# A change to a kernel

A Trainium2 kernel in Tile for eight cores. Each change is traced through the code before it is run; then its result is given, and at the end why.

## The inputs

From the reference program:

~~~python
kernel_name = 'mk_conv_preact_d2_conv_nchw64_r2_66e8d2'
~~~

The reference program's inputs, by name, type and shape, before any split over the cores:

~~~text
x: bfloat16 [16, 32, 64, 64]
L0_conv_w: bfloat16 [32, 32, 3, 3]
L0_conv_b: bfloat16 [32]
L0_conv_w_child: bfloat16 [32, 32, 3, 3]
L0_conv_b_child: bfloat16 [32]
L0_conv_gate: bfloat16 [1]
L1_conv_dictionary: bfloat16 [512, 256]
~~~

## The kernel

This version passes the check below. Parts that the changes do not touch are left out, as marked.

~~~python
import numpy as np
import concourse.tile as tile
from concourse import bass, mybir
from concourse.alu_op_type import AluOpType as A
from concourse.libnrt import PhysicalAddress, get_dma_mask_from_physical, logical_to_physical_core_id
ACT = mybir.ActivationFunctionType
F32 = mybir.dt.float32
BF = mybir.dt.bfloat16
FR = mybir.dt.float32r
X = mybir.AxisListType.X
KMAX = 5
DEPS = 1e-5
def input_shard_spec():
    return {"x": (("core_a", "core_b", "hbm"), None, None, None)}
def _phys(logical, node_id_4):
    return logical_to_physical_core_id(logical, node_id_4, trn_type="TRN2")
def _mask(src, dst):
    return get_dma_mask_from_physical(src, dst)
def _consts():
    p = np.arange(128)
    ident = np.eye(128, dtype=np.float32)
    mean4 = (p[:, None] % 32 == p[None, :] % 32).astype(np.float32) * 0.25
    m32 = (p[:, None] % 32 == np.arange(32)[None, :]).astype(np.float32)
    return np.ascontiguousarray(np.concatenate([ident, mean4, m32], axis=1))
class Plan:
    GAP = {"DD": 0.13, "PP": 0.0, "AA": 0.1, "GG": 0.1, "DP": 0.28, "AP": 0.18, "DA": 0.15, "AD": 0.16}
    WINDOW = 0.08
    def __init__(self):
        self.tasks, self.lead = {}, {}
    def add(self, name, engine, dur, deps, fn, lead=0.0):
        self.lead[name] = lead
        assert name not in self.tasks and all(d in self.tasks for d in deps), (name, deps)
        self.tasks[name] = (engine, dur, tuple(deps), fn)
    def gap(self, a, b):
        return self.GAP.get(a + b, 0.2)
    def emit(self, filler=None):
        names = list(self.tasks)
        tail = {}
        for nm_ in reversed(names):
            tail.setdefault(nm_, 0.0)
            engine, dur, deps, _ = self.tasks[nm_]
            for d in deps:
                de = self.tasks[d][0]
                step = tail[nm_] + (min(dur) if isinstance(dur, tuple) else dur) + self.gap(de[0], engine[0])
                tail[d] = max(tail.get(d, 0.0), step)
        free = {"D": 0.0, "P": 0.9, "A": 0.0, "G": 0.0}
        end, where, left = {}, {}, set(names)
        while left:
            options = []
            for nm_ in left:
                engine, dur, deps, _ = self.tasks[nm_]
                if any(d in left for d in deps):
                    continue
                durs = dur if isinstance(dur, tuple) else (dur,)
                best = None
                for e, du in zip(engine, durs):
                    start = max([free[e]] + [end[d] + self.gap(where[d], e) for d in deps])
                    if best is None or start + du < best[0] + best[2]:
                        best = (start, e, du)
                options.append((best, nm_))
            first = min(o[0][0] for o in options)
            near = [o for o in options if o[0][0] <= first + self.WINDOW]
            (start, e, du), nm_ = max(near, key=lambda o: (tail[o[1]] + self.lead[o[1]], o[1]))
            if e == "P" and filler:
                while start - free["P"] > 0.16 and filler(end, free["P"]):
                    free["P"] += 0.131
            self.tasks[nm_][3](e) if len(self.tasks[nm_][0]) > 1 else self.tasks[nm_][3]()
            free[e] = end[nm_] = start + du
            where[nm_] = e
            left.remove(nm_)
def kernel(tc: tile.TileContext, ins: dict, outs: list) -> None:
    nc = tc.nc
    V, S, P, T = nc.vector, nc.scalar, nc.gpsimd, nc.tensor
    x = ins["x"]
    out = outs[0]
    table = nc.inline_tensor(_consts())
    ties = nc.inline_tensor((1.0 - np.arange(256) * 2.0**-22).astype(np.float32)[None])
    from contextlib import ExitStack
    with ExitStack() as es:
        cst = es.enter_context(tc.sbuf_pool(name="cst", bufs=1))
        pp = es.enter_context(tc.psum_pool(name="pp", bufs=1))
        def bank(i, dtype=F32):
            return pp.tile([128, 512 if dtype == F32 else 1024], dtype, name=f"bank{i}", tag=f"bank{i}", bufs=1)
        Hb = {(0, t): bank(t) for t in range(2)}
        xr = [cst.tile([128, 16, 64], BF, name=f"xr{n}") for n in range(2)]
        w0 = cst.tile([128, 2, 288], BF, name="w0")
        bb = cst.tile([128, 2], BF, name="bb")
        gt = cst.tile([128, 1], BF, name="gt")
        ct = cst.tile([128, 288], F32, name="ct")
        dr = cst.tile([128, 4, 256], BF, name="dr")
        nm = [cst.tile([128, 2, 256], F32, name=f"nm{n}") for n in range(2)]
        def load_w(eng, i, nm_):
            eng.dma_start(out=w0[:, i, :], in_=ins[nm_][:].rearrange("o c a b -> o (c a b)")
                          .unsqueeze(0).to_broadcast([4, 32, 288]))
        def load_x(eng, n):
            src = x[n]
            eng.dma_start(out=xr[n][:].rearrange("p a b -> p (a b)"),
                          in_=bass.AP(src.tensor, src.offset, [[64, 4], [256, 512], [1, 64]]))
# ... lines 99 to 109 left out
        ident = ct[:, 0:128]
        mean4 = ct[:, 128:256]
        m32 = ct[:, 256:288]
        x1 = [cst.tile([128, 16, 64], F32, name=f"x1_{n}") for n in range(2)]
        z = [cst.tile([128, 2, 4, 4, 32], FR, name=f"z{n}") for n in range(2)]
        Dn = cst.tile([128, 4, 256], FR, name="Dn")
        DT = cst.tile([128, 2, 4, 4, 32], BF, name="DT")
        Ghi = cst.tile([128, 2, 256], BF, name="Ghi")
        Glo = cst.tile([128, 2, 256], BF, name="Glo")
        with ExitStack() as es2:
            st = es2.enter_context(tc.sbuf_pool(name="st", bufs=1))
            py = [[bank(2 + 2 * n + h)[:].rearrange("p (a b) -> p a b", a=8) for h in range(2)] for n in range(2)]
            wz = st.tile([128, 512], BF, name="wz")
            V.memset(wz[:], 0.0)
            epsb = cst.tile([128, 1], F32, name="epsb")
            V.memset(epsb[:], 1e-5)
            ones1 = cst.tile([128, 128], F32, name="ones1")
            V.memset(ones1[:], 1.0)
            dummy = st.tile([128, 1], F32, name="dummy")
            S.activation(dummy[:], epsb[:], ACT.Sigmoid)
            Wx = st.tile([128, 2, 3, 4, 32], FR, name="Wx")
            W = st.tile([128, 3, 4, 32], FR, name="W3")
            V.memset(W[:].bitcast(F32), 0.0)
            V.memset(Wx[:].bitcast(F32), 0.0)
            xn = [st.tile([128, 18, 68], FR, name=f"xn{n}") for n in range(2)]
# ... lines 135 to 140 left out
            def warm(count):
                for _ in range(count):
                    T.matmul(pw, wz[:, 0:128], wz[:], start=True, stop=True)
            bs = {k: st.tile([128, 2, 6], F32, name=f"bs{k}") for k in ("a0", "a1", "b0", "b1")}
            aff = {}
            def stats(k, h):
                n = int(k[1])
                src = xr[n][:, 8 * h:8 * h + 8, :] if k[0] == "a" else py[n][h]
                V.bn_stats(out=bs[k][:, h, :], in_=src.rearrange("p a b -> p (a b)"))
            def aggr(k):
                mv = st.tile([128, 2], F32, name="mv_" + k)
                V.bn_aggr(out=mv[:], in_=bs[k][:].rearrange("p a b -> p (a b)"))
                aff[k] = [mv]
            def second(k):
                mv = aff[k][0]
                V.scalar_tensor_tensor(out=mv[:, 1:2], in0=mv[:, 0:1], scalar=mv[:, 0:1], in1=mv[:, 1:2],
                                       op0=A.mult, op1=A.add)
            def gather4(k):
                pm = bank(2 if k == "b1" else 6)[:, 0:2]
                T.matmul(pm, mean4, aff[k][0][:], start=True, stop=True)
                aff[k].append(pm)
            def var_a(k):
                ms = st.tile([128, 2], F32, name="ms_" + k)
                V.tensor_copy(ms[:], aff[k][1])
                aff[k].append(ms)
            def var_b(k):
                ms = aff[k][2]
                nv = st.tile([128, 1], F32, name="nv_" + k)
                V.scalar_tensor_tensor(out=nv[:], in0=ms[:, 0:1], scalar=ms[:, 0:1], in1=ms[:, 1:2],
                                       op0=A.mult, op1=A.subtract)
                aff[k].append(nv)
            def var_c(k):
                ve = st.tile([128, 1], F32, name="ve_" + k)
                V.tensor_scalar(out=ve[:], in0=aff[k][3][:], scalar1=-1.0, scalar2=0.0, op0=A.mult, op1=A.max)
                S.activation(ve[:], ve[:], ACT.Sqrt, bias=epsb[:])
                aff[k].append(ve)
            def rstd(k):
                rs = st.tile([128, 1], F32, name="rs_" + k)
                V.reciprocal(out=rs[:], in_=aff[k][4][:])
                aff[k].append(rs)
            def shift(k):
                nb = st.tile([128, 1], F32, name="nb_" + k)
                V.scalar_tensor_tensor(out=nb[:], in0=aff[k][2][:, 0:1], scalar=-1.0, in1=aff[k][5][:],
                                       op0=A.mult, op1=A.mult)
                aff[k].append(nb)
            def norm_x(n, eng, lo, hi):
                rs, nb = aff[f"a{n}"][5:7]
                if eng is S:
                    S.activation(xn[n][:, lo + 1:hi + 1, 2:66], xr[n][:, lo:hi, :], ACT.Identity, bias=nb[:], scale=rs[:])
                else:
                    V.tensor_scalar(out=xn[n][:, lo + 1:hi + 1, 2:66], in0=xr[n][:, lo:hi, :], scalar1=rs[:],
                                    scalar2=nb[:], op0=A.mult, op1=A.add)
            def norm_z(n, h, t):
                rs, nb = aff[f"b{n}"][5:7]
                src = py[n][h].rearrange("p (g t a) (b j) -> p t g (a b) j", g=2, t=2, j=4)[:, t]
                dst = z[n][:, t, :, 2 * h:2 * h + 2].rearrange("p j g r -> p g r j")
                if h == 0:
                    S.activation(dst, src, ACT.Identity, bias=nb[:], scale=rs[:])
                else:
                    V.tensor_scalar(out=dst, in0=src, scalar1=rs[:], scalar2=nb[:], op0=A.mult, op1=A.add)
            def conv_x(n, h):
                T.matmul(py[n][h], identb[:], xr[n][:, 8 * h:8 * h + 8, :], start=True, stop=False)
            def conv_mats(n, h, which):
                for m in which:
                    if m < 3:
                        T.matmul(py[n][h], W[:, m].rearrange("p a b -> p (a b)"),
                                 xn[n][:, 8 * h + 1:8 * h + 9, 1 + m:65 + m], start=False, stop=False)
                    else:
                        i, dx = (m - 3) % 2, (m - 3) // 2
                        T.matmul(py[n][h], Wx[:, i, dx].rearrange("p a b -> p (a b)"),
                                 xn[n][:, 8 * h + 2 * i:8 * h + 8 + 2 * i, 1 + dx:65 + dx],
                                 start=False, stop=m == 8)
            def correlate(n, t):
                for j in range(4):
                    T.matmul(Hb[n, t][:, 0:256], z[n][:, t, j].rearrange("p g r -> p (g r)"),
                             Dn[:, j, :], start=j == 0, stop=j == 3, skip_group_check=True)
            beff = st.tile([128, 1], F32, name="beff")
            def evacuate(n, h):
                S.activation(x1[n][:, 8 * h:8 * h + 8, :], py[n][h], ACT.Identity, bias=beff[:])
            order = tc.manual_schedule(engines={
                mybir.EngineType.PE, mybir.EngineType.DVE, mybir.EngineType.Activation, mybir.EngineType.Pool})
            order.__enter__()
            wsum = st.tile([128, 2], F32, name="wsum")
            V.tensor_reduce(out=wsum[:, 0:1], in_=w0[:, 0, :], op=A.add, axis=X, apply_absolute_value=True)
            wab = st.tile([128, 288], BF, name="wab")
            S.activation(wab[:], w0[:, 1, :], ACT.Abs, accum_out=wsum[:, 1:2])
            sg = st.tile([128, 1], F32, name="sg")
            S.activation(sg[:], gt[:], ACT.Sigmoid)
            S.activation(dummy[:], epsb[:], ACT.Sqrt)
            onesr = st.tile([128, 2], FR, name="onesr")
            S.copy(onesr[:], ones1[:, 0:2])
            dsq = st.tile([128, 4, 256], FR, name="dsq")
            S.activation(dsq[:].rearrange("p a b -> p (a b)"), dr[:].rearrange("p a b -> p (a b)"), ACT.Square)
            identb = cst.tile([128, 128], BF, name="identb")
            P.tensor_copy(identb[:], ident)
            identr = cst.tile([128, 128], FR, name="identr")
# ... lines 237 to 240 left out
            sc = st.tile([128, 2], F32, name="sc")
            hs = st.tile([128, 2], F32, name="hs")
            nhs = st.tile([128, 2], F32, name="nhs")
# ... lines 244 to 248 left out
            tn = [st.tile([128, 288], BF, name=f"tn{i}") for i in range(2)]
            tq = [st.tile([128, 288], BF, name=f"tq{i}") for i in range(2)]
            def below(i):
                V.tensor_scalar(out=tn[i][:], in0=w0[:, i, :], scalar1=nhs[:, i:i + 1], scalar2=None, op0=A.is_lt)
            def ternary(i):
                V.scalar_tensor_tensor(out=tq[i][:], in0=w0[:, i, :], scalar=hs[:, i:i + 1], in1=tn[i][:],
                                       op0=A.is_gt, op1=A.subtract)
            below(1)
            aggr("a0")
            sc2 = st.tile([128, 1], F32, name="sc2")
            V.tensor_tensor(out=sc2[:], in0=sc[:, 1:2], in1=sg[:], op=A.mult)
            below(0)
            second("a0")
            conv_x(0, 0)
            conv_x(0, 1)
            gather4("a0")
            ternary(1)
            wc = st.tile([128, 288], F32, name="wc")
            S.activation(wc[:], tq[1][:], ACT.Copy, scale=sc2[:])
            ternary(0)
            var_a("a0")
            var_b("a0")
            var_c("a0")
            we = st.tile([128, 3, 3, 32], F32, name="we")
            V.scalar_tensor_tensor(out=we[:].rearrange("p a b c -> p (a b) c").rearrange("p t c -> p c t"),
                                   in0=tq[0][:].rearrange("p (c t) -> p c t", t=9), scalar=sc[:, 0:1],
                                   in1=wc[:].rearrange("p (c t) -> p c t", t=9), op0=A.mult, op1=A.add)
            rstd("a0")
            wt = st.tile([128, 3, 3, 32], F32, name="wt")
            for dy in (1, 0, 2):
                V.transpose(wt[:, 2 - dy].rearrange("p a b -> p (a b)"), we[:, dy].rearrange("p a b -> p (a b)"))
            shift("a0")
            warm(3)
            pn = bank(6)[:, 0:4].rearrange("p (a b) -> p a b", a=2)
            for c in range(2):
                for j in range(4):
                    T.matmul(pn[:, c, :], dsq[:, j, 128 * c:128 * c + 128], onesr[:],
                             start=(c == 0 and j == 0), stop=j == 3, skip_group_check=True)
            pg = bank(7)[:].rearrange("p (a b) -> p a b", a=2)
            for c in range(2):
                for j in range(4):
                    T.matmul(pg[:, c, :], dr[:, j, 128 * c:128 * c + 128], dr[:, j, :],
                             start=(c == 0 and j == 0), stop=j == 3, skip_group_check=True)
            warm(1)
            for q, eng in ((1, P), (2, S), (3, V), (0, P)):
                sl = slice(32 * q, 32 * q + 32)
                lo, hi = max(q - 1, 0), min(q + 1, 3)
                (eng.copy if eng is S else eng.tensor_copy)(
                    W[sl, :, lo:hi + 1, :], wt[sl, lo + 1 - q:hi + 2 - q].rearrange("p y x c -> p x y c"))
            P.tensor_copy(Wx[96:128, 0, :, 0, :], wt[96:128, 2])
            P.tensor_copy(Wx[0:32, 1, :, 3, :], wt[0:32, 0])
            norm_x(0, V, 0, 5)
            norm_x(0, S, 5, 9)
            nrm = st.tile([128, 2], F32, name="nrm")
            S.activation(nrm[:], pn[:, :, 0], ACT.Sqrt)
            norm_x(0, V, 9, 13)
            norm_x(0, S, 13, 16)
            conv_mats(0, 0, range(4))
            stats("a1", 0)
            stats("a1", 1)
            V.tensor_scalar(out=nrm[:], in0=nrm[:], scalar1=1e-10, scalar2=None, op0=A.add)
            aggr("a1")
            inv = st.tile([128, 2], F32, name="inv")
            V.reciprocal(out=inv[:], in_=nrm[:])
            second("a1")
            di = [st.tile([128, 128], F32, name=f"di{c}") for c in range(2)]
            for c in range(2):
                V.tensor_scalar(out=di[c][:], in0=ident, scalar1=inv[:, c:c + 1], scalar2=None, op0=A.mult)
            gather4("a1")
            conv_mats(0, 0, range(4, 6))
            pi_ = bank(6)[:, 0:256].rearrange("p (a b) -> p a b", a=2)
            for c in range(2):
                T.matmul(pi_[:, c, :], ones1[:], di[c][:], start=True, stop=True)
            conv_mats(0, 0, range(6, 9))
            conv_mats(0, 1, range(9))
            var_a("a1")
            invb = st.tile([128, 256], F32, name="invb")
            S.copy(invb[:], pi_.rearrange("p a b -> p (a b)"))
            for j in range(4):
                P.tensor_tensor(out=Dn[:, j, :], in0=dr[:, j, :], in1=invb[:], op=A.mult)
            var_b("a1")
            var_c("a1")
            stats("b0", 0)
            rstd("a1")
            shift("a1")
            V.scalar_tensor_tensor(out=beff[:], in0=bb[:, 1:2], scalar=sg[:], in1=bb[:, 0:1], op0=A.mult, op1=A.add)
            evacuate(0, 0)
            norm_x(1, V, 0, 9)
            norm_x(1, S, 9, 16)
            evacuate(0, 1)
            conv_x(1, 0)
            conv_mats(1, 0, range(4))
            stats("b0", 1)
            aggr("b0")
            second("b0")
            Gf = st.tile([128, 2, 256], F32, name="Gf")
            eb = st.tile([128, 128], BF, name="eb")
            P.tensor_scalar(out=eb[:], in0=ident, scalar1=DEPS, scalar2=None, op0=A.mult)
            def gram(c):
                V.scalar_tensor_tensor(out=Gf[:, c, :], in0=pg[:, c, :], scalar=inv[:, c:c + 1], in1=invb[:],
                                       op0=A.mult, op1=A.mult)
            gram(0)
            gather4("b0")
            conv_mats(1, 0, range(4, 9))
            conv_x(1, 1)
            conv_mats(1, 1, range(1))
            var_a("b0")
            var_b("b0")
            var_c("b0")
            gram(1)
            rstd("b0")
            shift("b0")
            om = es2.enter_context(tc.sbuf_pool(name="om", bufs=1))
            sig = [[om.tile([128, 2, 256], BF, name=f"sig{n}{k}") for k in range(KMAX)] for n in range(2)]
            At = [[om.tile([128, 2, 2, 128], BF, name=f"At{n}{k}") for k in range(KMAX)] for n in range(2)]
            GA = [om.tile([128, 2, 2, 6, 128], BF, name=f"GA{n}") for n in range(2)]
            GR = [[om.tile([128, 2, 256], FR, name=f"GR{n}{k}") for k in range(KMAX - 2)] for n in range(2)]
            mx = [om.tile([128, 2, KMAX], F32, name=f"mx{n}") for n in range(2)]
            PX = [om.tile([128, 2, KMAX, KMAX], F32, name=f"PX{n}") for n in range(2)]
            dgs = [[[om.tile([128, 128], FR, name=f"dg{n}{t}{j}") for j in range(KMAX - 2)] for t in range(2)]
                   for n in range(2)]
            dgb = [[[om.tile([128, 128], BF, name=f"db{n}{t}{j}") for j in range(KMAX)] for t in range(2)]
                   for n in range(2)]
            cf = [om.tile([128, 2, 2, 128], BF, name=f"cf{n}") for n in range(2)]
            ob = [cst.tile([128, 4, 4, 64], BF, name=f"ob{n}") for n in range(2)]
            one, two = (7, 4), (6, 5)
            for n in range(2):
                P.memset(PX[n][:], -1.0)
                P.memset(PX[n][:, :, 0, :], 0.0)
            plan = Plan()
            add = plan.add
            def glo():
                P.tensor_tensor(out=Glo[:], in0=Gf[:], in1=Ghi[:], op=A.subtract)
                for c in range(2):
                    P.tensor_tensor(out=Glo[:, c, 128 * c:128 * c + 128], in0=Glo[:, c, 128 * c:128 * c + 128],
                                    in1=eb[:], op=A.add)
            def root(k):
                ve = st.tile([128, 1], F32, name="ve_" + k)
                V.tensor_scalar(out=ve[:], in0=aff[k][3][:], scalar1=-1.0, scalar2=0.0, op0=A.mult, op1=A.max)
                aff[k].append(ve)
            def open_h1(t):
                Hb[1, t] = bank(2 + t)
                correlate(1, t)
            for t in range(2):
                for h in range(2):
                    plan.add(f"z0{h}{t}", "AD"[h], 0.45, (), lambda h=h, t=t: norm_z(0, h, t), lead=20.0)
                plan.add(f"cor0{t}", "P", 0.53, (f"z00{t}", f"z01{t}"), lambda t=t: correlate(0, t), lead=20.0)
            add("ghi", "A", 0.52, (), lambda: S.copy(Ghi[:], Gf[:]))
            add("glo", "G", 2.0, ("ghi",), glo)
            add("conv11a", "P", 1.05, (), lambda: conv_mats(1, 1, range(1, 5)))
            add("conv11", "P", 1.05, ("conv11a",), lambda: conv_mats(1, 1, range(5, 9)))
            add("stat10", "D", 0.6, (), lambda: stats("b1", 0))
            add("stat11", "D", 0.6, ("conv11",), lambda: stats("b1", 1))
            add("aggr1", "D", 0.08, ("stat10", "stat11"), lambda: aggr("b1"))
            add("second1", "D", 0.13, ("aggr1",), lambda: second("b1"))
            add("mean1", "P", 0.1, ("second1",), lambda: gather4("b1"))
            add("vara1", "D", 0.07, ("mean1",), lambda: var_a("b1"))
            add("varb1", "D", 0.07, ("vara1",), lambda: var_b("b1"))
            add("varc1", "D", 0.07, ("varb1",), lambda: root("b1"))
            add("root1", "A", 0.19, ("varc1",), lambda: S.activation(aff["b1"][4][:], aff["b1"][4][:], ACT.Sqrt,
                                                                      bias=epsb[:]))
            add("rstd1", "D", 0.08, ("root1",), lambda: rstd("b1"))
            add("shift1", "D", 0.07, ("rstd1",), lambda: shift("b1"))
            for h in range(2):
                add(f"evac1{h}", "A", 0.57, ("conv11",) if h else (), lambda h=h: evacuate(1, h))
            for t in range(2):
                for h in range(2):
                    add(f"z1{h}{t}", "AD"[h], 0.45, ("shift1",), lambda h=h, t=t: norm_z(1, h, t))
                add(f"cor1{t}", "P", 0.53, (f"z10{t}", f"z11{t}", "vara1"), lambda t=t: open_h1(t))
            vals = {}
            def correlations_t(n):
                ph = bank(two[n])[:].rearrange("p (c f) -> p c f", c=2)
                for c in range(2):
                    for j in range(4):
                        T.matmul(ph[:, c], Dn[:, j, 128 * c:128 * c + 128],
                                 z[n][:, :, j].rearrange("p t g r -> p t (g r)"),
                                 start=(c == 0 and j == 0), stop=j == 3, skip_group_check=True)
                vals["ph", n] = ph.rearrange("p c (t f) -> p (c t) f", t=2)
            def correlations_hi(n):
                S.copy(GA[n][:, :, :, 0, :].rearrange("p c t f -> p (c t) f"), vals["ph", n])
            def correlations_lo(n):
                V.tensor_tensor(out=GA[n][:, :, :, 5, :].rearrange("p c t f -> p (c t) f"), in0=vals["ph", n],
                                in1=GA[n][:, :, :, 0, :].rearrange("p c t f -> p (c t) f"), op=A.subtract)
            absH = [om.tile([128, 2, 256], F32, name=f"absH{n}") for n in range(2)]
            scr = [om.tile([128, 2, 256], F32, name=f"scr{n}") for n in range(2)]
            def magnitude(n, k, t):
                S.activation(absH[n][:, t, :], Hb[n, t][:, 0:256], ACT.Abs)
            def largest(n, k, t):
                V.tensor_tensor_reduce(out=scr[n][:, t, :], in0=absH[n][:, t, :], in1=nm[n][:, t, :],
                                       op0=A.mult, op1=A.max, scale=1.0, scalar=1e-30,
                                       accum_out=mx[n][:, t, k:k + 1])
            def onehot(n, k, t):
                V.tensor_scalar(out=sig[n][k][:, t, :], in0=scr[n][:, t, :], scalar1=mx[n][:, t, k:k + 1],
                                scalar2=None, op0=A.is_equal)
            def exclude(n, k, t):
                P.tensor_tensor(out=nm[n][:, t, :], in0=nm[n][:, t, :], in1=sig[n][k][:, t, :], op=A.subtract)
            def turn(n, k, t):
                pt = bank((one, two)[t][n], BF)[:, 0:256].rearrange("p (c f) -> p c f", c=2)
                for c in range(2):
                    T.transpose(pt[:, c], sig[n][k][:, t, 128 * c:128 * c + 128], identb[:])
                vals["pt", n, t] = pt
            def turned(n, k, t):
                S.copy(At[n][k][:, :, t, :], vals["pt", n, t])
            def gather(n, k):
                m = k
                a = At[n][k]
                pdg = bank(one[n])[:, 0:64 * (1 + m)].rearrange("p (t j q) -> p t j q", t=2, j=1 + m)
                for t in range(2):
                    for lo in range(2):
                        for c in range(2):
                            for g in range(4):
                                sl = slice(32 * g, 32 * g + 32)
                                js = slice(5, 6) if lo else slice(0, 1 + m)
                                T.matmul(pdg[sl, t, 0:1] if lo else pdg[sl, t], a[:, c, t, sl],
                                         GA[n][:, c, t, js, sl],
                                         start=(t == 0 and c == 0 and lo == 0), stop=(lo == 1 and c == 1),
                                         tile_position=(0, 32 * g), skip_group_check=True)
                vals["pdg", n] = pdg
            def tmp(nm_, n, m, shape):
                return om.tile([128] + shape, F32, name=f"{nm_}{n}", tag=f"{nm_}{n}{m}")
            es_ = [[om.tile([128, 2, KMAX], F32, name=f"e{n}{i}") for i in range(2)] for n in range(2)]
            def mask(n, k):
                mk = vals["mk", n] = tmp("mk", n, k, [2 * (1 + k), 32])
                V.tensor_tensor(out=mk[:], in0=vals["pdg", n].rearrange("p t j q -> p (t j) q"),
                                in1=m32.unsqueeze(1).to_broadcast([128, 2 * (1 + k), 32]), op=A.mult)
            def pick(n, k):
                vals["e", n] = es_[n][k % 2]
                if k == 0:
                    V.tensor_reduce(out=es_[n][0][:, :, 0], in_=vals["mk", n][:], op=A.add, axis=X, negate=True)
                else:
                    r = vals["r", n] = tmp("r", n, k, [2, 1 + k])
                    V.tensor_reduce(out=r[:].rearrange("p t j -> p (t j)"), in_=vals["mk", n][:], op=A.add, axis=X)
            def products(n, k):
                g = vals["r", n][:, :, 1:]
                pr = vals["pr", n] = tmp("pr", n, k, [2, 1 + k, k])
                V.tensor_tensor(out=pr[:], in0=PX[n][:, :, 0:1 + k, 0:k],
                                in1=g.unsqueeze(2).to_broadcast([128, 2, 1 + k, k]), op=A.mult)
            def sums(n, k):
                br = vals["br", n] = tmp("br", n, k, [2, 1 + k])
                V.tensor_reduce(out=br[:], in_=vals["pr", n][:], op=A.add, axis=X)
            def weight(n, k):
                ww = vals["ww", n] = tmp("ww", n, 0, [2, 1])
                g, b = vals["r", n][:, :, 1:], vals["br", n][:, :, 1:]
                if k == 1:
                    V.scalar_tensor_tensor(out=ww[:], in0=g, scalar=-1.0, in1=b, op0=A.mult, op1=A.mult)
                else:
                    gb = tmp("gb", n, k, [2, k])
                    for t in range(2):
                        V.tensor_tensor_reduce(out=gb[:, t], in0=g[:, t], in1=b[:, t], op0=A.mult, op1=A.add,
                                               scale=-1.0, scalar=0.0, accum_out=ww[:, t])
            def residual(n, k):
                hk = vals["hk", n] = tmp("hk", n, 0, [2, 1])
                V.tensor_tensor(out=hk[:], in0=vals["r", n][:, :, 0:1], in1=vals["br", n][:, :, 0:1], op=A.add)
            def norm(n, k):
                nn = vals["nn", n] = tmp("nn", n, 0, [2, 1])
                V.tensor_scalar(out=nn[:], in0=vals["ww", n][:], scalar1=1.0 - DEPS, scalar2=1.0, op0=A.min,
                                op1=A.subtract)
            def newest(n, k):
                V.tensor_tensor(out=vals["e", n][:, :, k:k + 1], in0=vals["hk", n][:], in1=vals["rn", n][:],
                                op=A.mult)
            def others(n, k):
                e = vals["e", n]
                V.tensor_tensor(out=e[:, :, 0:k], in0=vals["br", n][:, :, 1:],
                                in1=e[:, :, k:k + 1].to_broadcast([128, 2, k]), op=A.mult)
            def invert(n, k):
                rn = vals["rn", n] = tmp("rn", n, 0, [2, 1])
                V.reciprocal(out=rn[:], in_=vals["nn", n][:])
# ... lines 516 to 530 left out
            def rows(n, k):
                pgr = vals["pgr", n] = bank(two[n])[:].rearrange("p (t f) -> p t f", t=2)
                for t in range(2):
                    for i, (gg, c2) in enumerate(((Ghi, 0), (Ghi, 1), (Glo, 0), (Glo, 1))):
                        T.matmul(pgr[:, t], At[n][k][:, c2, t, :], gg[:, c2, :], start=(t == 0 and i == 0),
                                 stop=i == 3, skip_group_check=True)
            def rows_out(n, k):
                S.copy(GR[n][k][:], vals["pgr", n])
            def columns(n, k):
                pga = vals["pga", n] = bank(one[n])[:].rearrange("p (c f) -> p c f", c=2)
                for c in range(2):
                    for c2 in range(2):
                        T.matmul(pga[:, c], Ghi[:, c2, 128 * c:128 * c + 128],
                                 At[n][k][:, c2].rearrange("p a b -> p (a b)"),
                                 start=(c == 0 and c2 == 0), stop=c2 == 1, skip_group_check=True)
            def columns_out(n, k):
                S.copy(GA[n][:, :, :, 1 + k, :].rearrange("p c t f -> p (c t) f"),
                       vals["pga", n].rearrange("p c (t f) -> p (c t) f", t=2))
            def diagonal(eng, dst, src, scale):
                if eng == "D":
                    V.tensor_scalar(out=dst, in0=src, scalar1=scale, scalar2=None, op0=A.mult)
                else:
                    S.activation(dst, src, ACT.Copy, scale=scale)
            def step_diag(eng, n, k, t, j):
                diagonal(eng, dgs[n][t][j][:], ident, vals["br", n][:, t, 1 + j:2 + j])
            def project(n, k, t, j):
                T.matmul(vals["pgr", n][:, t], dgs[n][t][j][:], GR[n][j][:, t, :], start=False, stop=True,
                         skip_group_check=True)
            scaled = [[om.tile([128, 256], FR, name=f"scaled{n}{t}") for t in range(2)] for n in range(2)]
            def scale(eng, n, k, t):
                diagonal(eng, scaled[n][t][:], vals["pgr", n][:, t], vals["e", n][:, t, k:k + 1])
            def accumulate(n, k, t):
                T.matmul(Hb[n, t][:, 0:256], identr[:], scaled[n][t][:], start=False, stop=True, skip_group_check=True)
            def final_x(n):
                xg = PX[n][:, :, 0, :]
                V.tensor_tensor(out=xg, in0=xg, in1=vals["e", n][:], op=A.add)
            def final_diag(eng, n, t, j):
                diagonal(eng, dgb[n][t][j][:], identb[:], PX[n][:, t, 0, j:j + 1])
            def coefficients(n, t):
                pc = vals["pc", n, t] = bank((two, one)[t][n])[:, 0:256].rearrange("p (c f) -> p c f", c=2)
                for j in range(KMAX):
                    for c in range(2):
                        T.matmul(pc[:, c, :], sig[n][j][:, t, 128 * c:128 * c + 128], dgb[n][t][j][:],
                                 start=(j == 0 and c == 0), stop=j == KMAX - 1, skip_group_check=True)
            def coefficients_out(n, t):
                S.copy(cf[n][:, :, t, :], vals["pc", n, t])
            def dictionary(c):
                pd = vals["pd", c] = bank((one, two)[c][0], BF)[:, 0:512]
                for j in range(4):
                    T.transpose(pd[:, 128 * j:128 * j + 128], dr[:, j, 128 * c:128 * c + 128], identb[:])
            def dictionary_out(c):
                S.activation(DT[:, c].rearrange("p a b c -> p (a b c)"), vals["pd", c], ACT.Copy, scale=inv[:, c:c + 1])
            on = [[om.tile([128, 4, 32, 4], BF, name=f"on{n}{t}") for t in range(2)] for n in range(2)]
            def reconstruct(n, t):
                po = vals["po", n, t] = bank((two, one)[t][n])[:].rearrange("p (j f) -> p j f", j=4)
                for j in range(4):
                    for c in range(2):
                        T.matmul(po[:, j], DT[:, c, j].rearrange("p a b -> p (a b)"), cf[n][:, c, t, :],
                                 start=(c == 0 and j == 0), stop=c == 1, skip_group_check=True)
            def combine(n, t):
                V.tensor_tensor(out=on[n][t][:],
                                in0=x1[n][:].rearrange("p (g t b) (w j) -> p t g (b w) j", g=4, t=2, j=4)[:, t],
                                in1=vals["po", n, t].rearrange("p j (g f) -> p g f j", g=4), op=A.subtract)
            def regroup(n, t):
                pr = vals["pq", n, t] = bank((two, one)[t][n])[:].rearrange("p (b q w) -> p b q w", b=2, q=4)
                for q in range(4):
                    for g in range(4):
                        T.matmul(pr[32 * g:32 * g + 32, :, q, :], identb[:, 32 * q:32 * q + 32],
                                 on[n][t][:, g].rearrange("p f j -> p (f j)"), start=q == 0, stop=True,
                                 tile_position=(0, 32 * g), skip_group_check=True)
            def store(eng, n, t, b):
                (V.tensor_copy if eng == "D" else S.copy)(ob[n][:, 2 * t + b], vals["pq", n, t][:, b])
            def both(pattern):
                return tuple(pattern + str(t) for t in range(2))
            for n in range(2):
                def add(name, *args, lead=(4.0, 0.0)[n]):
                    first = name[:2] in ("ab", "tt", "eq", "tr", "at", "dg", "ac", "up") and name[4] == "0"
                    plan.add(name, *args, lead=lead + 0.0 * first)
                free2 = () if n == 0 else ("evac11",)
                L = lambda f, *a: (lambda: f(*a))
                F = lambda f, *a: (lambda e: f(e, *a))
                zs = () if n == 0 else ("z100", "z101", "z110", "z111")
                add(f"ct{n}", "P", 1.1, free2 + zs if n else ("z000", "z001", "z010", "z011"), L(correlations_t, n))
                add(f"ch{n}", "A", 0.48, (f"ct{n}",), L(correlations_hi, n))
                add(f"cl{n}", "D", 0.6, (f"ch{n}",), L(correlations_lo, n))
                for k in range(KMAX):
                    u = f"{n}{k}"
                    v = f"{n}{k - 1}"
                    for t in range(2):
                        ready = (f"cor{n}{t}",) if k == 0 else (f"up{v}{t}",)
                        add(f"ab{u}{t}", "A", 0.264, ready + ((f"tt{v}{t}",) if k else ()), L(magnitude, n, k, t))
                        add(f"tt{u}{t}", "D", 0.343, (f"ab{u}{t}",) + ((f"ex{v}{t}",) if k else ()), L(largest, n, k, t))
                        add(f"eq{u}{t}", "D", 0.263, (f"tt{u}{t}",), L(onehot, n, k, t))
                        if k < KMAX - 1:
                            add(f"ex{u}{t}", "G", 0.58, (f"eq{u}{t}",), L(exclude, n, k, t))
                        prior = ()
                        if k == 0:
                            prior = (f"cl{n}",) if t else (("evac10",) if n else ())
                        elif t:
                            prior = both(f"sv{v}")
                        else:
                            prior = (f"co{v}",)
                        add(f"tr{u}{t}", "P", 0.15, (f"eq{u}{t}",) + prior, L(turn, n, k, t))
                        add(f"at{u}{t}", "A", 0.264, (f"tr{u}{t}",), L(turned, n, k, t))
                    add(f"ga{u}", "P", 0.45, both(f"at{u}") + (f"cl{n}",) + ((f"co{v}",) if k else ()), L(gather, n, k))
                    add(f"mk{u}", "D", 0.07 + 0.067 * (1 + k), (f"ga{u}",), L(mask, n, k))
                    pk = ((f"xt{v}",) + (both(f"up{v}"))) if k else ()
# ... lines 638 to 651 left out
                    add(f"xt{u}", "G", 1.2 if k else 0.15, solved + ((f"rn{u}",) if k else ()), L(extend, n, k))
                    add(f"ro{u}", "P", 1.1, both(f"at{u}") + ("glo",), L(rows, n, k))
                    if k < KMAX - 2:
                        add(f"rw{u}", "A", 0.48, (f"ro{u}",), L(rows_out, n, k))
# ... lines 656 to 683 left out
            def filler(end, now):
                for n in range(2):
                    for k in range(KMAX):
                        if end.get(f"ab{n}{k}0", 99e3) + 0.5 < now and f"up{n}{k}0" not in end:
                            T.matmul(Hb[n, 0][:, 256:512], wz[:, 0:128], wz[:, 0:256], start=False, stop=True,
                                     skip_group_check=True)
                            return True
                return False
            plan.emit(filler)
            order.__exit__(None, None, None)
        ev = [[cst.tile([128, 7, 512], BF, name=f"ev{n}{t}") for t in range(2)] for n in range(2)]
# ... lines 695 to 719 left out
~~~

## The check

Each version is built for the chip and then run in the instruction-level simulator with its race detector on. The run must end, and the outputs must be finite and agree with the reference within bounds. A version can fail by a data race, a semaphore race, a deadlock, NaN or inf, wrong values, a read of memory that it has not written, or a refusal by the build. The simulator fills memory that was never written with NaN and refuses most reads of bytes that still belong to an earlier tile. Tile gives a tile its slot at its first write; tiles of one tag take their slots in the order in which the code first writes them, while other ready work may be reordered; a deadlock over slots is found when the kernel is built.

## Change 1, to the kernel above

~~~diff
--- before.py
+++ after.py
@@ -43,7 +43,7 @@
                 de = self.tasks[d][0]
                 step = tail[nm_] + (min(dur) if isinstance(dur, tuple) else dur) + self.gap(de[0], engine[0])
                 tail[d] = max(tail.get(d, 0.0), step)
-        free = {"D": 0.0, "P": 0.9, "A": 0.0, "G": 0.0}
+        free = {"D": 0.2, "P": 1.2, "A": 0.35, "G": 2.1}
         end, where, left = {}, {}, set(names)
         while left:
             options = []
@@ -156,7 +156,7 @@
                 V.scalar_tensor_tensor(out=mv[:, 1:2], in0=mv[:, 0:1], scalar=mv[:, 0:1], in1=mv[:, 1:2],
                                        op0=A.mult, op1=A.add)
             def gather4(k):
-                pm = bank(2 if k == "b1" else 6)[:, 0:2]
+                pm = Hb[0, 1][:, 0:2] if k == "a1" else bank(2 if k == "b1" else 6)[:, 0:2]
                 T.matmul(pm, mean4, aff[k][0][:], start=True, stop=True)
                 aff[k].append(pm)
             def var_a(k):
@@ -297,67 +297,13 @@
                     W[sl, :, lo:hi + 1, :], wt[sl, lo + 1 - q:hi + 2 - q].rearrange("p y x c -> p x y c"))
             P.tensor_copy(Wx[96:128, 0, :, 0, :], wt[96:128, 2])
             P.tensor_copy(Wx[0:32, 1, :, 3, :], wt[0:32, 0])
-            norm_x(0, V, 0, 5)
-            norm_x(0, S, 5, 9)
             nrm = st.tile([128, 2], F32, name="nrm")
-            S.activation(nrm[:], pn[:, :, 0], ACT.Sqrt)
-            norm_x(0, V, 9, 13)
-            norm_x(0, S, 13, 16)
-            conv_mats(0, 0, range(4))
-            stats("a1", 0)
-            stats("a1", 1)
-            V.tensor_scalar(out=nrm[:], in0=nrm[:], scalar1=1e-10, scalar2=None, op0=A.add)
-            aggr("a1")
             inv = st.tile([128, 2], F32, name="inv")
-            V.reciprocal(out=inv[:], in_=nrm[:])
-            second("a1")
             di = [st.tile([128, 128], F32, name=f"di{c}") for c in range(2)]
-            for c in range(2):
-                V.tensor_scalar(out=di[c][:], in0=ident, scalar1=inv[:, c:c + 1], scalar2=None, op0=A.mult)
-            gather4("a1")
-            conv_mats(0, 0, range(4, 6))
-            pi_ = bank(6)[:, 0:256].rearrange("p (a b) -> p a b", a=2)
-            for c in range(2):
-                T.matmul(pi_[:, c, :], ones1[:], di[c][:], start=True, stop=True)
-            conv_mats(0, 0, range(6, 9))
-            conv_mats(0, 1, range(9))
-            var_a("a1")
             invb = st.tile([128, 256], F32, name="invb")
-            S.copy(invb[:], pi_.rearrange("p a b -> p (a b)"))
-            for j in range(4):
-                P.tensor_tensor(out=Dn[:, j, :], in0=dr[:, j, :], in1=invb[:], op=A.mult)
-            var_b("a1")
-            var_c("a1")
-            stats("b0", 0)
-            rstd("a1")
-            shift("a1")
-            V.scalar_tensor_tensor(out=beff[:], in0=bb[:, 1:2], scalar=sg[:], in1=bb[:, 0:1], op0=A.mult, op1=A.add)
-            evacuate(0, 0)
-            norm_x(1, V, 0, 9)
-            norm_x(1, S, 9, 16)
-            evacuate(0, 1)
-            conv_x(1, 0)
-            conv_mats(1, 0, range(4))
-            stats("b0", 1)
-            aggr("b0")
-            second("b0")
             Gf = st.tile([128, 2, 256], F32, name="Gf")
             eb = st.tile([128, 128], BF, name="eb")
             P.tensor_scalar(out=eb[:], in0=ident, scalar1=DEPS, scalar2=None, op0=A.mult)
-            def gram(c):
-                V.scalar_tensor_tensor(out=Gf[:, c, :], in0=pg[:, c, :], scalar=inv[:, c:c + 1], in1=invb[:],
-                                       op0=A.mult, op1=A.mult)
-            gram(0)
-            gather4("b0")
-            conv_mats(1, 0, range(4, 9))
-            conv_x(1, 1)
-            conv_mats(1, 1, range(1))
-            var_a("b0")
-            var_b("b0")
-            var_c("b0")
-            gram(1)
-            rstd("b0")
-            shift("b0")
             om = es2.enter_context(tc.sbuf_pool(name="om", bufs=1))
             sig = [[om.tile([128, 2, 256], BF, name=f"sig{n}{k}") for k in range(KMAX)] for n in range(2)]
             At = [[om.tile([128, 2, 2, 128], BF, name=f"At{n}{k}") for k in range(KMAX)] for n in range(2)]
@@ -389,32 +335,77 @@
             def open_h1(t):
                 Hb[1, t] = bank(2 + t)
                 correlate(1, t)
+            def gram(c):
+                V.scalar_tensor_tensor(out=Gf[:, c, :], in0=pg[:, c, :], scalar=inv[:, c:c + 1], in1=invb[:],
+                                       op0=A.mult, op1=A.mult)
+            def spread():
+                for c in range(2):
+                    V.tensor_scalar(out=di[c][:], in0=ident, scalar1=inv[:, c:c + 1], scalar2=None, op0=A.mult)
+            def norms():
+                for c in range(2):
+                    T.matmul(Hb[0, 0][:, 128 * c:128 * c + 128], ones1[:], di[c][:], start=c == 0, stop=True,
+                             skip_group_check=True)
+            def normed(eng, j):
+                (V if eng == "D" else P).tensor_tensor(out=Dn[:, j, :], in0=dr[:, j, :], in1=invb[:], op=A.mult)
+            def chain(k, deps, extra=()):
+                add("ag" + k, "D", 0.08, deps, lambda: aggr(k))
+                add("se" + k, "D", 0.13, ("ag" + k,), lambda: second(k))
+                add("me" + k, "P", 0.05, ("se" + k,) + extra, lambda: gather4(k))
+                add("va" + k, "D", 0.07, ("me" + k,), lambda: var_a(k))
+                add("vb" + k, "D", 0.13, ("va" + k,), lambda: var_b(k))
+                add("vc" + k, "D", 0.07, ("vb" + k,), lambda: root(k))
+                add("rt" + k, "A", 0.19, ("vc" + k,), lambda: S.activation(aff[k][4][:], aff[k][4][:], ACT.Sqrt,
+                                                                          bias=epsb[:]))
+                add("rs" + k, "D", 0.08, ("rt" + k,), lambda: rstd(k))
+                add("sh" + k, "D", 0.07, ("rs" + k,), lambda: shift(k))
+            def normalize(n, deps):
+                for i, (lo, hi, e, du) in enumerate(((0, 5, "D", 0.52), (5, 9, "A", 0.49), (9, 13, "D", 0.42),
+                                                     (13, 16, "A", 0.44))):
+                    add(f"nx{n}{i}", e, du, deps, lambda e=e, lo=lo, hi=hi: norm_x(n, V if e == "D" else S, lo, hi))
+            def convolve(n):
+                for h in range(2):
+                    if n:
+                        add(f"c{n}{h}x", "P", 0.26, (), lambda h=h: conv_x(n, h))
+                    need = (f"nx{n}0", f"nx{n}1") if h == 0 else (f"nx{n}1", f"nx{n}2", f"nx{n}3")
+                    for i, r in enumerate((range(3), range(3, 6), range(6, 9))):
+                        need = need + ((f"c{n}{h}x",) if n and i == 0 else ()) + ((f"c{n}{h}{i - 1}",) if i else ())
+                        add(f"c{n}{h}{i}", "P", 0.79, need, lambda h=h, r=r: conv_mats(n, h, r))
+                    add(f"sb{n}{h}", "D", 0.6, (f"c{n}{h}2",), lambda h=h: stats(f"b{n}", h))
+                    add(f"evac{n}{h}", "A", 0.57, (f"c{n}{h}2", "beff"), lambda h=h: evacuate(n, h))
+            add("beff", "D", 0.13, (), lambda: V.scalar_tensor_tensor(
+                out=beff[:], in0=bb[:, 1:2], scalar=sg[:], in1=bb[:, 0:1], op0=A.mult, op1=A.add))
+            normalize(0, ())
+            add("nrm", "A", 0.06, (), lambda: S.activation(nrm[:], pn[:, :, 0], ACT.Sqrt))
+            add("nrm2", "D", 0.07, ("nrm",), lambda: V.tensor_scalar(out=nrm[:], in0=nrm[:], scalar1=1e-10,
+                                                                    scalar2=None, op0=A.add))
+            add("inv", "D", 0.08, ("nrm2",), lambda: V.reciprocal(out=inv[:], in_=nrm[:]))
+            for h in range(2):
+                add(f"sa{h}", "D", 0.6, (), lambda h=h: stats("a1", h))
+            convolve(0)
+            chain("a1", ("sa0", "sa1"))
+            add("di", "D", 0.4, ("inv",), spread)
+            add("inb", "P", 0.27, ("di",), norms)
+            add("invb", "A", 0.264, ("inb",), lambda: S.copy(invb[:], Hb[0, 0][:, 0:256]))
+            for j in range(4):
+                add(f"dn{j}", "GD", (0.625, 0.3), ("invb",), lambda e, j=j: normed(e, j))
+            for c in range(2):
+                add(f"gr{c}", "D", 0.4, ("invb",), lambda c=c: gram(c))
+            add("ghi", "A", 0.52, ("gr0", "gr1"), lambda: S.copy(Ghi[:], Gf[:]))
+            add("glo", "G", 2.0, ("ghi",), glo)
+            normalize(1, ("sha1",))
+            convolve(1)
+            chain("b0", ("sb00", "sb01"), ("nrm",))
+            dn = tuple(f"dn{j}" for j in range(4))
             for t in range(2):
                 for h in range(2):
-                    plan.add(f"z0{h}{t}", "AD"[h], 0.45, (), lambda h=h, t=t: norm_z(0, h, t), lead=20.0)
-                plan.add(f"cor0{t}", "P", 0.53, (f"z00{t}", f"z01{t}"), lambda t=t: correlate(0, t), lead=20.0)
-            add("ghi", "A", 0.52, (), lambda: S.copy(Ghi[:], Gf[:]))
-            add("glo", "G", 2.0, ("ghi",), glo)
-            add("conv11a", "P", 1.05, (), lambda: conv_mats(1, 1, range(1, 5)))
-            add("conv11", "P", 1.05, ("conv11a",), lambda: conv_mats(1, 1, range(5, 9)))
-            add("stat10", "D", 0.6, (), lambda: stats("b1", 0))
-            add("stat11", "D", 0.6, ("conv11",), lambda: stats("b1", 1))
-            add("aggr1", "D", 0.08, ("stat10", "stat11"), lambda: aggr("b1"))
-            add("second1", "D", 0.13, ("aggr1",), lambda: second("b1"))
-            add("mean1", "P", 0.1, ("second1",), lambda: gather4("b1"))
-            add("vara1", "D", 0.07, ("mean1",), lambda: var_a("b1"))
-            add("varb1", "D", 0.07, ("vara1",), lambda: var_b("b1"))
-            add("varc1", "D", 0.07, ("varb1",), lambda: root("b1"))
-            add("root1", "A", 0.19, ("varc1",), lambda: S.activation(aff["b1"][4][:], aff["b1"][4][:], ACT.Sqrt,
-                                                                      bias=epsb[:]))
-            add("rstd1", "D", 0.08, ("root1",), lambda: rstd("b1"))
-            add("shift1", "D", 0.07, ("rstd1",), lambda: shift("b1"))
-            for h in range(2):
-                add(f"evac1{h}", "A", 0.57, ("conv11",) if h else (), lambda h=h: evacuate(1, h))
+                    add(f"z0{h}{t}", "AD"[h], 0.45, ("shb0",), lambda h=h, t=t: norm_z(0, h, t))
+                add(f"cor0{t}", "P", 0.53, (f"z00{t}", f"z01{t}", "invb", "vaa1") + dn, lambda t=t: correlate(0, t))
+            chain("b1", ("sb10", "sb11"), ("evac00",))
             for t in range(2):
                 for h in range(2):
-                    add(f"z1{h}{t}", "AD"[h], 0.45, ("shift1",), lambda h=h, t=t: norm_z(1, h, t))
-                add(f"cor1{t}", "P", 0.53, (f"z10{t}", f"z11{t}", "vara1"), lambda t=t: open_h1(t))
+                    add(f"z1{h}{t}", "AD"[h], 0.45, ("shb1",), lambda h=h, t=t: norm_z(1, h, t))
+                add(f"cor1{t}", "P", 0.53, (f"z10{t}", f"z11{t}", "vab1", "evac00", "evac01") + dn,
+                    lambda t=t: open_h1(t))
             vals = {}
             def correlations_t(n):
                 ph = bank(two[n])[:].rearrange("p (c f) -> p c f", c=2)
@@ -603,14 +594,14 @@
             def both(pattern):
                 return tuple(pattern + str(t) for t in range(2))
             for n in range(2):
-                def add(name, *args, lead=(4.0, 0.0)[n]):
+                def add(name, *args, lead=(5.0, 0.0)[n]):
                     first = name[:2] in ("ab", "tt", "eq", "tr", "at", "dg", "ac", "up") and name[4] == "0"
                     plan.add(name, *args, lead=lead + 0.0 * first)
                 free2 = () if n == 0 else ("evac11",)
                 L = lambda f, *a: (lambda: f(*a))
                 F = lambda f, *a: (lambda e: f(e, *a))
                 zs = () if n == 0 else ("z100", "z101", "z110", "z111")
-                add(f"ct{n}", "P", 1.1, free2 + zs if n else ("z000", "z001", "z010", "z011"), L(correlations_t, n))
+                add(f"ct{n}", "P", 1.1, free2 + zs if n else ("z000", "z001", "z010", "z011", "vab0"), L(correlations_t, n))
                 add(f"ch{n}", "A", 0.48, (f"ct{n}",), L(correlations_hi, n))
                 add(f"cl{n}", "D", 0.6, (f"ch{n}",), L(correlations_lo, n))
                 for k in range(KMAX):
@@ -625,7 +616,7 @@
                             add(f"ex{u}{t}", "G", 0.58, (f"eq{u}{t}",), L(exclude, n, k, t))
                         prior = ()
                         if k == 0:
-                            prior = (f"cl{n}",) if t else (("evac10",) if n else ())
+                            prior = (f"cl{n}",) if t else (("evac10",) if n else ("gr0", "gr1"))
                         elif t:
                             prior = both(f"sv{v}")
                         else:
~~~

### Trace

1. The hunks, in order.
 - `free` start times: D 0.2, P 1.2, A 0.35, G 2.1. This touches emission order only.
 - `gather4`: for "a1" it writes `Hb[0, 1][:, 0:2]` (bank 1), for "b1" bank 2, otherwise bank 6.
 - The straight-line block from `norm_x(0, V, 0, 5)` to `shift("b0")` is removed. The tiles nrm, inv, di, invb, Gf and eb stay.
 - New plan tasks: chains a1, b0 and b1; normalize, convolve, spread, norms (bank 0, columns 0:256), normed, gram. z0 loses `lead=20.0`.
 - Lead for n=0 goes from 4.0 to 5.0.
 - `ct0` gains "vab0".
 - `tr000` gains "gr0", "gr1".

2. `free` changes nothing but the order in which `emit` calls the functions. That call order is the program order, and `manual_schedule` covers PE, DVE, Activation and Pool. A missing dependency in the plan is therefore settled only by the emission order.

3. Python binding. `chain`, `normalize` and `convolve` take k and n as parameters, and the loop variables are bound as defaults. `add` is rebound only after these calls. One-letter engines are called with no argument, and `normed` under "GD" receives e. The printed names (aga1, sb00, nx00, c000) do not repeat in the printed lines; lines 638-651 and 656-683 are left out, so a clash there cannot be checked. Closed as far as printed.

4. Does each convolution half have its rows? Half 0 reads xn rows 0..9. nx00 writes 1..5 and nx01 writes 6..9. Half 1 reads 8..17. nx01, nx02 (10..13) and nx03 (14..16) are all in `need`. Rows 0 and 17 are padding, which the change does not touch. For n=1, `conv_x` opens the bank with start=True and c1h0 depends on it; for n=0 it precedes the plan. Closed.

5. Bank 0. `norms` has start=True at c=0 and start=False at c=1. The Trainium skill's PSUM page says that the first clears the bits of the whole bank, and that a later matmul overwrites where bits are clear. So columns 128:256 are overwritten correctly. `invb` reads 0:256, and cor00 lists "invb". Closed.

6. Bank 1. gather4("a1") writes columns 0:2, var_a reads them, and both cor0t list "vaa1". Closed.

7. Bank 6. From the a0 means to ct0, the tiles are the a0 means, pn, the b0 means and ct0. `meb0` lists "nrm", the last reader of pn, and ct0 lists "vab0". Bank 7: pg's last readers are gr0 and gr1, which tr000 lists. The deps of `dictionary` (banks 7 and 6) are left out. Closed on the printed lines.

8. Dn. ct0 reads `Dn[:, j]` but lists no dn task. Could it be emitted first? ct0 waits for all four z0 tasks and hence for the whole b0 chain. inb waits only for P to have nothing with a longer tail, and once meb0 gets P, inb follows it. From meb0 to the end of the z0 tasks is about 2.5 to 3 units; from inb to the starts of the dn tasks is about 0.6 to 2. The order is thin but comes out right.

9. Bank 2. `gather4("b1")` calls `bank(2 if k == "b1" else 6)`: a new tile of tag bank2, bufs=1. The slot's owner is py[0][0]. Its readers are stats("b0", 0), evac00 and norm_z(0, 0, t), that is z000 and z001. `chain("b1", ("sb10", "sb11"), ("evac00",))` lists only evac00. Previously the z0 tasks had no deps and lead 20, so they came first. Now they wait for "shb0". Can meb1 be emitted before z001?

10. P by hand. D takes sa0 and sa1 first for their long tails, so the first conv0 chunk ends near 2.9. The a1 chain ends near 4.7, and nx10 to nx13 end near 5.3-5.75, so conv1 is ready at about 5.6-6.0. At 5.41 one last-level conv0 chunk goes (to 6.2). The other competes with c100 and c110, whose tails are longer by two chunks of 0.79, and with c101 and c111, longer by one. So conv0's last chunk may finish only near 10, with conv1 close to finished too.

11. A correction to any idea that b0 runs well ahead of b1. meb0's tail lacks the statistics, aggr, second and gaps that c112 still has ahead of it, about 1.6 units. With similar tails for images 0 and 1, c112 outranks meb0 when both can start at free[P]. meb0 then goes out near 11.0, when c112 ends. sb11 ends near 11.8 and meb1 becomes ready near 12.6.

12. After meb0, the va, vb, vc, rt, rs and sh steps with gaps take about 1.9, more when D is also running sb11. So shb0 is near 12.9 or later, z000 near 13.1 and z001 near 13.5. meb1 at 12.6 has the earliest start, beyond the window of 0.08, so it is emitted before both z tasks. If the tails tie, the name order favours c112 and c102 over c002, and the b1 chain may even precede meb0 itself.

13. The consequence. PE's meb1 waits for py[0][0] to be released, after z001. z001 on A stands behind what was emitted before it there. vab1, about 0.25 after meb1, can precede shb0 on D, and rtb1 near 13.3 precedes z001 on A. vab1 needs meb1's output, and rtb1 needs it through vcb1. The loop is: meb1 waits for z001, z001 sits behind rtb1 (or waits for shb0 behind vab1), and that waits for meb1. `manual_schedule` keeps the emission order on each engine, so nothing breaks the loop.

14. Banks 3, 4 and 5. open_h1(1) takes bank 3 from py[0][1] listing evac01 and vab1 but not z010 or z011; it comes later through shb1, so it is less exposed. tr100 on bank 4 lists evac10 and follows z100 and z110; z101 is near it. Bank 5 is closed by `zs` and evac11.

15. Weighing. Arithmetic, operands and bits close. The open place is bank 2, where the new tile is ordered after evac00 but not after z000 and z001. The tails by hand favour meb1 ahead of z001, which gives a slot cycle found at the build. Left-out lines feed the tails, so a longer image-0 tail could still bring the z tasks first and let it pass. The forecast is a deadlock, with moderate confidence.

Verdict before the run: it deadlocks (chance of passing: 40 in 100).

### Result

The version deadlocked.

~~~text
concourse.bass_interp.DeadlockException: Deadlock detected!
Tile bank2_448 (needed by I-449, InstMatmult from kernel.py::160) is waiting for a slot of tag 'bank2' (without tag= or offset=, a tile's tag is its name) of pool 'pp' (bufs=1); all of that tag's slots are held by bank2_135.
If the tiles on a line above must be live at the same time, raise bufs= for their tag or give some of them another tag.
Core 0, ins I-451, InstMatmult from kernel.py::160 deadlocked waiting for instruction I-449, InstMatmult from kernel.py::160 to start in instruction I-451
Core 0, ins I-454, InstTensorCopy from kernel.py::164 deadlocked waiting for instruction I-449, InstMatmult from kernel.py::160 to complete in instruction I-454
Core 0, ins I-456, InstTensorCopy from kernel.py::164 deadlocked waiting for instruction I-451, InstMatmult from kernel.py::160 to complete in instruction I-456
Core 0, ins I-456, InstTensorCopy from kernel.py::164 deadlocked waiting for instruction I-454, InstTensorCopy from kernel.py::164 to start in instruction I-456
Core 0, ins I-458, InstTensorScalarPtr from kernel.py::169 deadlocked waiting for instruction I-454, InstTensorCopy from kernel.py::164 to complete in instruction I-458
Core 0, ins I-458, InstTensorScalarPtr from kernel.py::169 deadlocked waiting for instruction I-456, InstTensorCopy from kernel.py::164 to start in instruction I-458
Core 0, ins I-461, InstTensorScalarPtr from kernel.py::169 deadlocked waiting for instruction I-458, InstTensorScalarPtr from kernel.py::169 to start in instruction I-461
Core 0, ins I-463, InstTensorScalarPtr from kernel.py::333 deadlocked waiting for instruction I-458, InstTensorScalarPtr from kernel.py::169 to complete in instruction I-463
Core 0, ins I-463, InstTensorScalarPtr from kernel.py::333 dead
~~~

## Trying a fix

Steps 9 and 12 found it. I-449 is meb1, opening bank2_448 while bank2_135 (py[0][0]) awaits z000 and z001; I-451 is meb0, emitted behind it, and I-456 its var_a. The message is cut. Plan edges can ensure that a slot's last readers come first; bank 3, bank 4 and Dn share the slip.

~~~diff
--- before.py
+++ after.py
@@ -401,9 +401,9 @@
                     add(f"z0{h}{t}", "AD"[h], 0.45, ("shb0",), lambda h=h, t=t: norm_z(0, h, t))
                 add(f"cor0{t}", "P", 0.53, (f"z00{t}", f"z01{t}", "invb", "vaa1") + dn, lambda t=t: correlate(0, t))
-            chain("b1", ("sb10", "sb11"), ("evac00",))
+            chain("b1", ("sb10", "sb11"), ("evac00", "z000", "z001"))
             for t in range(2):
                 for h in range(2):
                     add(f"z1{h}{t}", "AD"[h], 0.45, ("shb1",), lambda h=h, t=t: norm_z(1, h, t))
-                add(f"cor1{t}", "P", 0.53, (f"z10{t}", f"z11{t}", "vab1", "evac00", "evac01") + dn,
+                add(f"cor1{t}", "P", 0.53, (f"z10{t}", f"z11{t}", "vab1", "evac00", "evac01", "z010", "z011") + dn,
                     lambda t=t: open_h1(t))
             vals = {}
@@ -602,5 +602,6 @@
                 F = lambda f, *a: (lambda e: f(e, *a))
                 zs = () if n == 0 else ("z100", "z101", "z110", "z111")
-                add(f"ct{n}", "P", 1.1, free2 + zs if n else ("z000", "z001", "z010", "z011", "vab0"), L(correlations_t, n))
+                add(f"ct{n}", "P", 1.1, (free2 + zs if n else ("z000", "z001", "z010", "z011", "vab0")) +
+                    ("dn0", "dn1", "dn2", "dn3"), L(correlations_t, n))
                 add(f"ch{n}", "A", 0.48, (f"ct{n}",), L(correlations_hi, n))
                 add(f"cl{n}", "D", 0.6, (f"ch{n}",), L(correlations_lo, n))
@@ -617,5 +618,5 @@
                         prior = ()
                         if k == 0:
-                            prior = (f"cl{n}",) if t else (("evac10",) if n else ("gr0", "gr1"))
+                            prior = (f"cl{n}",) if t else (("evac10", "z101") if n else ("gr0", "gr1"))
                         elif t:
                             prior = both(f"sv{v}")
~~~

With z000 and z001 before meb1, all readers of py[0][0] precede the new bank 2 tile. cor11 now follows z010 and z011, tr100 follows z101, and both ct tasks follow all four Dn writes. Every added name is registered earlier and no edge closes a cycle. The remaining risk is a left-out task, such as the dictionary's, that relied on inv or Ghi being written earlier; the changed emission order could expose it. Chance of passing: 83 in 100.

The patched version passed the check.

The run confirms that the deadlock is gone; the patched version was not run on a chip. The edges from z000 and z001 cure the fault and give up the freedom to emit meb1 before those two tasks; the other added edges restrict cor10, cor11, tr100, ct0 and ct1 as well. `Dn` does not share the slip over last readers: it is no slot of a shared tag, and what ct0 lacked was an edge from the tasks that write `Dn`, without which it could be emitted ahead of them and read unwritten memory. The edges for bank 3, bank 4 and `Dn` were not tested alone, so none is proven necessary. Since the loop over `t` shares one list, cor10 also waits for z010 and z011, though it opens bank 2; only cor11 needs them.

## Why change 1 failed

The rule, from the code and the message: with `bufs=1` and each engine's order kept by `manual_schedule`, nothing that the old tile's last readers need may sit behind the new tile's first writer. Emitting that writer after those readers ensures it. Before the change the b0 chain came ahead of the plan, and the z0 tasks had no deps and `lead=20.0`.

On a chip. The build stops while the instructions are being ordered, so no program exists and nothing reaches a chip.

The trace in hindsight. The forecast was right. Step 9 decided it: meb1's dependency list omits z000 and z001. Step 13's cycle is close: I-456 waiting for I-454 shows vab0, and so shb0, behind vab1. But the block begins earlier, with meb0 already behind meb1 on PE.

Step 11 is false, "meb0 then goes out near 11.0", before meb1; only step 12's aside, "may even precede meb0 itself", fits.
Step 12, "take about 1.9": the printed durations and gaps sum to 1.51.
Step 13, "rtb1 near 13.3": from meb1 at 12.6 they give about 13.53.
Step 11's times also lose a chunk: by step 10, eight chunks of 0.79 remain at 5.41, so the convolutions end near 11.73, not 11.0.
Step 2, "changes nothing but the order", is too strong: `free` also enters the choice of engine for a "GD" task and the count of filler matmuls.

Steps 10 to 13 estimate an order whose tails rest partly on left-out lines. No run tests alone step 14's bank 3 doubt, its tr100 doubt or step 8's order for `Dn`. The patched version adds z010 and z011 to both cor1 tasks, z101 to tr100, and the four dn tasks to ct0 and ct1.

To carry over. When straight-line code becomes scheduled tasks under `manual_schedule`, list every access to the old tile for each task that first writes a new tile of a `bufs=1` tag, and check that neither these accesses nor anything they wait for can come behind that task. An edge from the task of each such access to that task is a simple way to ensure it.
